# A change to a kernel

A Trainium2 kernel in raw Bass. Each change is traced through the code before it is run; then its result is given, and at the end why.

## The inputs

The reference program's inputs, by name, type and shape:

~~~text
x: float32 [8, 512, 2048]
ctx_4096: float32 [8, 512, 2048]
mask_Bx1x4096_ff1: float32 [8, 1, 2048]
g_xattn: float32 [1]
g_ffn: float32 [1]
L0_xattn_Wq: float32 [256, 512]
L0_xattn_bq: float32 [256]
L0_xattn_Wk: float32 [256, 512]
L0_xattn_bk: float32 [256]
L0_xattn_Wv: float32 [256, 512]
L0_xattn_bv: float32 [256]
L0_xattn_Wo: float32 [512, 256]
L0_xattn_bo: float32 [512]
L0_ffn_router_weight: float32 [64, 2048]
L0_ffn_router_bias: float32 [64]
L0_ffn_expert_bias: float32 [64, 2048]
~~~

## The kernel

This version passes the check below. Parts that the changes do not touch are left out, as marked.

~~~python
from contextlib import ExitStack
import concourse.bass as bass
from concourse import mybir
F32 = mybir.dt.float32
F32R = mybir.dt.float32r
BF16 = mybir.dt.bfloat16
F16 = mybir.dt.float16
ALU = mybir.AluOpType
ACT = mybir.ActivationFunctionType
AX = mybir.AxisListType
NB, D, S = 8, 512, 2048
DT = D // 128
E = 256
H, DH = 8, 32
W = 128
U = 256
NU = S // U
SB = S // 128
NX = 64
EPS = 1e-5
SHIFT = 9.0
BIG = 1e9
QSCALE = 1.0 / float(DH) ** 0.5
def bf16_parts(v):
    import numpy as np
    parts, rest = [], np.float32(v)
    for _ in range(3):
        bits = np.array([rest], np.float32).view(np.uint32)
        bits = (bits + 0x7FFF + ((bits >> 16) & 1)) & np.uint32(0xFFFF0000)
        p = bits.view(np.float32)[0]
        parts.append(float(p))
        rest = np.float32(rest - p)
    return parts
SLOTS = dict(z32=-22, z_hi=-19, z_lo=-18, q=-16, q_hi=-14, q_lo=-13, k=-13, k32=-11, k_hi=-10, k_lo=-9, mk=-22, rows=-20, v=-8, v32=-7, v1=-6, vr=-5, v2=-4, v3=-3, S=0, top=1, exp=2, PT=3, pt_hi=4, pt_lo=5, PV=6, on=7, gelu=39, g2=40, OT=42, ot_hi=43, ot_lo=44, WO=45, x1=46, WO_gap=2, bn2=49, norm2=26, R0=29, R_gap=17, h=0, hT=2, ht_hi=3, ht_lo=4, R=5, L=5, LT=6, c_top=7, c_exp=8, c_w=9, wT=11, wt_hi=12, wt_lo=13, xa=10, mix=14, x2=15, bn1=70, norm1=103)
SIDE = dict(z_lo="gpsimd", k_lo="gpsimd", vr="gpsimd", v3="gpsimd")
class Queues:
    def __init__(self, make):
        self.make, self.sems, self.count = make, {}, {}
        self.list = {e: [] for e in ("sync", "scalar", "vector", "gpsimd", "tensor")}
        self.seen = {e: {} for e in self.list}
    def op(self, eng, sem, fn, *waits, inc=1):
        if sem not in self.sems:
            self.sems[sem], self.count[sem] = self.make(sem), 0
        for name, n in waits:
            if self.seen[eng].get(name, 0) < n:
                self.seen[eng][name] = n
                self.list[eng].append(("wait", name, n))
        self.count[sem] += inc
        self.list[eng].append(("do", fn, sem, inc))
        return sem, self.count[sem]
    def wait(self, eng, *waits):
        for name, n in waits:
            if self.seen[eng].get(name, 0) < n:
                self.seen[eng][name] = n
                self.list[eng].append(("wait", name, n))
    def play(self, eng, e):
        for it in self.list[eng]:
            if it[0] == "wait":
                e.wait_ge(self.sems[it[1]], it[2])
            else:
                it[1](e).then_inc(self.sems[it[2]], it[3])
def gated_block_kernel(nc, x, ctx, mask, g_x, g_f, wqT, wkT, wvT, woT, bq, bk, bv, bo, wrT, rb, eb, out):
    with ExitStack() as st:
        def sb(name, shape, dt=F32):
            return st.enter_context(nc.sbuf_tensor(name, shape, dt))
        def pb(name):
            return st.enter_context(nc.psum_tensor(name, [128, 512], F32))
        Q = Queues(lambda n: st.enter_context(nc.semaphore("s_" + n)))
        op = Q.op
        X = [sb(f"X{i}", [128, DT, S]) for i in range(2)]
        wqk_hi = sb("wqk_hi", [128, DT, 2 * E], F32R)
        wqk_lo = sb("wqk_lo", [128, DT, 2 * E], F32R)
        wv = sb("wv", [128, DT, E])
        wo_hi = sb("wo_hi", [128, 2, D], F32R)
        wo_lo = sb("wo_lo", [128, 2, D], F32R)
        wr2 = sb("wr2", [128, SB, 2 * NX], F32R)
        eb2 = sb("eb2", [128, S], F32R)
        kz_hi = [sb(f"kz_hi{i}", [128, 2, 4, U], F32R) for i in range(2)]
        kz_lo = [sb(f"kz_lo{i}", [128, 2, 4, U], F32R) for i in range(2)]
        z32 = sb("z32", [128, DT, U])
        z_hi = sb("z_hi", [128, DT, U], F32R)
        z_lo = sb("z_lo", [128, DT, U], F32R)
        cx = [sb(f"cx{i}", [128, DT, W]) for i in range(3)]
        q_hi = [sb(f"q_hi{i}", [128, 2, U], F32R) for i in range(2)]
        q_lo = [sb(f"q_lo{i}", [128, 2, U], F32R) for i in range(2)]
        k32 = sb("k32", [128, 2, U])
        k_hi = sb("k_hi", [128, 2, U], F32R)
        k_lo = sb("k_lo", [128, 2, U], F32R)
        NP = 2
        P32 = [sb(f"P32_{i}", [128, 4, W]) for i in range(NP)]
        pt_hi = [sb(f"pt_hi{i}", [128, 4, W], F16) for i in range(2)]
        pt_lo = [sb(f"pt_lo{i}", [128, 4, W], F16) for i in range(2)]
        NV = 3
        NRW = 5
        LATER = -6
        v32 = sb("v32", [128, H, DH])
# ... lines 97 to 99 left out
        ot_hi = sb("ot_hi", [128, 2, U], F32R)
        ot_lo = sb("ot_lo", [128, 2, U], F32R)
        hc = [sb(f"hc{i}", [128, 2, U]) for i in range(2)]
        ht_hi = sb("ht_hi", [128, 2, U], F32R)
        ht_lo = sb("ht_lo", [128, 2, U], F32R)
        rows = [sb(f"rows{i}", [128, U], BF16) for i in range(NRW)]
        mk = [sb(f"mk{i}", [128, U]) for i in range(2)]
# ... lines 107 to 110 left out
        cst = sb("cst", [128, 24])
        bvb = sb("bvb", [128, E])
        rbb = sb("rbb", [128, NX])
# ... lines 114 to 116 left out
        bn2 = sb("bn2", [128, DT, 4, 6])
        mv2 = sb("mv2", [128, DT, 2])
# ... lines 119 to 122 left out
        L = sb("L", [128, U])
        lg = sb("lg", [128, 2, NX])
        lr = sb("lr", [128, 2, NX])
        ex = sb("ex", [128, 2, NX])
        w2 = sb("w2", [128, 2, 2 * NX])
        t8 = sb("t8", [128, 2, 8])
        sc = sb("sc", [128, 2, 8])
        wt_hi = sb("wt_hi", [128, 2, 128], F32R)
        wt_lo = sb("wt_lo", [128, 2, 128], F32R)
        half = sb("half", [128, DT])
        NR = 6
        ring = [pb(f"ring{i}") for i in range(NR)]
        idle = [(i, ()) for i in range(NR)]
        PO = pb("PO")
        PR = pb("PR")
        def take():
            assert idle, "no bank: its readers are queued too late"
            i, w = idle.pop(0)
            return i, ring[i], w
        def give(i, *readers):
            idle.append((i, readers))
        def mm(*parts):
            def fn(e):
                for o, a, b, s0, s1 in parts:
                    last = e.matmul(o, a, b, start=s0, stop=s1)
                return last
            return fn
        def tr(*parts):
            def fn(e):
                for o, a, i in parts:
                    last = e.transpose(o, a, i)
                return last
            return fn
        def f32(ap):
            return ap.bitcast(F32)
        BQ, BK, TG, TF, SH, M05 = 0, 2, 4, 5, 6, 7
        stage = X[1]
        wst = stage[:, 0, :].rearrange("p (k n) -> p k n", k=DT)
        def load(sem, dst, src, *waits):
            return op("sync", sem, lambda e: e.dma_start(dst, src), *waits, inc=16)
        xv = x.rearrange("b (t p) s -> b t p s", p=128)
        ov = out.rearrange("b (t p) s -> b t p s", p=128)
        cv = ctx.rearrange("b (t p) s -> b p t s", p=128)
        mflat = mask.rearrange("b o s -> (b o) s")
        load("w_x", cst[:, TG:TG + 1], g_x[None, :].to_broadcast([128, 1]))
        load("w_x", cst[:, TF:TF + 1], g_f[None, :].to_broadcast([128, 1]))
        load("w_x", cst[:, BQ:BQ + 2], bq)
        t_small = load("w_x", cst[:, BK:BK + 2], bk)
        x_in = [[load(f"x0_{t}", X[0][:, t, :], xv[0, t]) for t in range(DT)]]
        load("w_qk", wst[:, :, 0:E], wqT.rearrange("(k p) n -> p k n", p=128))
        t_qk = load("w_qk", wst[:, :, E:2 * E], wkT.rearrange("(k p) n -> p k n", p=128))
        t_wv = load("w_v", wv[:], wvT.rearrange("(k p) n -> p k n", p=128))
        t_bv = load("w_v", bvb[:], bv[None, :].to_broadcast([128, E]))
        mT = stage[:, 1, 0:128]
        t_mT = load("w_mT", mT, mflat.rearrange("b (w i) -> (b w) i", i=128))
        mneg = stage[:, 1, 640:768]
        wost = stage[:, 1, 1024:2048].rearrange("p (k n) -> p k n", k=2)
        t_wo = load("w_o", wost, woT.rearrange("(k p) n -> p k n", p=128))
        bost = stage[0:6, 2, 0:512]
        t_bo = load("w_bo", bost, bo[None, :].to_broadcast([6, D]))
        t_rb = load("w_rb", rbb[:], rb[None, :].to_broadcast([128, NX]))
        wrst = stage[:, 3, 0:1024].rearrange("p (k n) -> p k n", k=SB)
        t_wr = load("w_r", wrst, wrT.rearrange("(k p) n -> p k n", p=128))
        def G(sem, fn, *w):
            return op("gpsimd", sem, fn, *w)
        def V(sem, fn, *w):
            return op("vector", sem, fn, *w)
        def A(sem, fn, *w):
            return op("scalar", sem, fn, *w)
        def Z(sem, fn, *w):
            return op(SIDE[sem], sem, fn, *w)
        def T(sem, fn, *w):
            return op("tensor", sem, fn, *w)
        a = G("g_set", lambda e: e.memset(ident[:], 0.0))
        t_id = G("g_set", lambda e: e.affine_select(out=ident[:], in_=ident[:], compare_op=ALU.not_equal, fill=1.0,
                                                   base=0, pattern=[[-1, 128]], channel_multiplier=1), a)
        b = G("g_set", lambda e: e.memset(id2[:], 0.0))
        b = G("g_set", lambda e: e.affine_select(out=id2[:], in_=id2[:], compare_op=ALU.not_equal, fill=1.0,
                                                 base=0, pattern=[[-1, NX]], channel_multiplier=1), b)
        t_id2 = G("g_set", lambda e: e.affine_select(out=id2[:], in_=id2[:], compare_op=ALU.not_equal, fill=1.0,
                                                     base=-NX, pattern=[[-1, NX]], channel_multiplier=1), b)
        G("g_set", lambda e: e.memset(half[:], -0.5))
        t_cst = G("g_set", lambda e: e.memset(cst[:, SH:SH + 1], SHIFT))
        t_vone = [G("g_set", lambda e, i=i, k=k: e.memset(vp[i][k][:, :, DH:DH + 1], 1.0 if k == 0 else 0.0))
                  for i in range(NV) for k in range(3)][-1]
        a = V("v_set", lambda e: e.memset(ones3[:], 1.0))
        bz = V("v_set", lambda e: e.memset(bo6[:], 0.0))
        for i in range(NRW):
            t_rz = V("v_set", lambda e, i=i: e.memset(rows[i][:], 0.0))
        a = G("g_set", lambda e: e.affine_select(out=ones3[:], in_=ones3[:], compare_op=ALU.is_ge, fill=0.0,
                                                 base=-6, pattern=[[0, 128]], channel_multiplier=1), a)
        t_ones3 = G("g_set", lambda e: e.affine_select(out=ones3[:], in_=ones3[:], compare_op=ALU.is_ge, fill=0.0,
                                                       base=8, pattern=[[0, 128]], channel_multiplier=-1), a)
        for i in range(2):
            G("g_kz", lambda e, i=i: e.memset(f32(kz_hi[i][:]), 0.0))
            t_kz0 = G("g_kz", lambda e, i=i: e.memset(f32(kz_lo[i][:]), 0.0))
        t_tg = A("a_set", lambda e: e.activation(cst[:, TG:TG + 2], cst[:, TG:TG + 2], ACT.Tanh), t_small)
        t_bq = V("v_set", lambda e: e.tensor_scalar(cst[:, BQ:BQ + 2], cst[:, BQ:BQ + 2], QSCALE, None, ALU.mult), t_small)
        def stats1(b, t, r, xin):
            return V("bn1", lambda e: e.bn_stats(bnst[:, t, r, :], X[b % 2][:, t, r * 512:(r + 1) * 512]), xin)
        def norm1(b, last, free):
            l = ln1[b % 2]
            for t in range(DT):
                v = V("bn1a", lambda e, t=t: e.bn_aggr(mv[:, t, :], bnst[:, t, :, :].rearrange("p a c -> p (a c)")), last, free)
            V("bn1b", lambda e: e.tensor_scalar(l[:, 0, :], mv[:, :, 0], -1.0, None, ALU.mult), v)
            v = V("bn1b", lambda e: e.tensor_scalar(l[:, 1, :], mv[:, :, 1], EPS, None, ALU.add))
            return G("rstd1", lambda e: e.tensor_tensor(l[:, 2, :], l[:, 1, :], half[:], ALU.pow), v)
        for t in range(DT):
            for r in range(4):
                last = stats1(0, t, r, x_in[0][t])
        n1 = {0: norm1(0, last, t_cst)}
        V("v_w", lambda e: e.tensor_scalar(wst[:, :, 0:E], wst[:, :, 0:E], QSCALE, None, ALU.mult), t_qk)
        a = V("v_w", lambda e: e.tensor_copy(wqk_hi[:, :, E:2 * E], wst[:, :, E:2 * E]))
        a = V("v_w", lambda e: e.tensor_copy(wqk_hi[:, :, 0:E], wst[:, :, 0:E]), a)
        t_wqk = V("v_w", lambda e: e.tensor_tensor(wqk_lo[:], wst, f32(wqk_hi[:]), ALU.subtract), a)
        tgr = stage[:, 1, 128:256]
        keep = stage[:, 1, 256:640].bitcast(BF16).rearrange("p (k i) -> p k i", k=6)
        rows_d = nc.dram_tensor("rows_d", (9, 128, 128), BF16, kind="Internal").ap()
        V("v_m", lambda e: e.tensor_scalar(tgr, mT, cst[:, TG:TG + 1], None, ALU.mult), t_mT, t_tg)
        a = V("v_m", lambda e: e.tensor_scalar(mneg, mT, 0.0, 1.0, ALU.is_gt, ALU.subtract))
        for k, part in enumerate(bf16_parts(BIG)):
            V("v_m", lambda e, k=k, part=part: e.tensor_scalar(keep[:, 3 + k, :], mneg, part, None, ALU.mult), a)
        a = V("v_m", lambda e: e.tensor_copy(keep[:, 0, :], tgr), a)
        a = V("v_m", lambda e: e.tensor_tensor(tgr, tgr, keep[:, 0, :], ALU.subtract), a)
        a = V("v_m", lambda e: e.tensor_copy(keep[:, 1, :], tgr), a)
        a = V("v_m", lambda e: e.tensor_tensor(keep[:, 2, :], tgr, keep[:, 1, :], ALU.subtract), a)
        for k0, src in ((0, keep[:, 0:2, :]), (2, keep[:, 0:3, :]), (5, keep[:, 0:1, :]), (6, keep[:, 3:6, :])):
            n = src.shape[1]
            t_keep = load("rows_d", rows_d[k0:k0 + n].rearrange("k p i -> p k i"), src, a)
        i, bank, w = take()
        a = T("setT", lambda e, bank=bank: e.transpose(bank[:, 0:128], mT, ident[:]), t_mT, t_id, *w)
        t_tgm = V("v_m", lambda e, bank=bank: e.tensor_scalar(tgm[:], bank[:, 0:128], cst[:, TG:TG + 1], None, ALU.mult), a, t_tg)
        give(i, t_tgm)
        def load_rows(u):
            free = (st_["WO", u - NRW, 1],) if u >= NRW else (t_keep, t_rz)
            st_["rows", u] = load(f"rows{u % NRW}", rows[u % NRW][0:9, :],
                                  rows_d[:, 2 * u:2 * u + 2, :].rearrange("k w i -> k (w i)"), *free)
        xin = {0: x_in[0]}
        st_ = {}
        def load_ctx(p):
            b, w = divmod(p, S // W)
            i = p % 3
            free = (st_["v", p - 3],) if p >= 3 else ()
            st_["cx", p] = load(f"cx{i}", cx[i][:], cv[b][:, :, w * W:(w + 1) * W], *free)
        def load_mask(u):
            b, c = divmod(u, NU)
            i = u % 2
            free = (st_["k32", u - 2],) if u >= 2 else ()
            t = load(f"mk{i}", mk[i][:], mflat[b:b + 1, c * U:(c + 1) * U].to_broadcast([128, U]), *free)
            st_["mk", u] = G("mk01", lambda e: e.tensor_scalar(mk[i][:], mk[i][:], 0.0, None, ALU.is_gt), t)
        def z_full(u):
            b, c = divmod(u, NU)
            l = ln1[b % 2]
            free = (st_["z_lo", u - 1],) if u else ()
            for t in range(DT):
                z = G("z32", lambda e, t=t: e.tensor_scalar(z32[:, t, :], X[b % 2][:, t, c * U:(c + 1) * U],
                                                            l[:, 0, t:t + 1], l[:, 2, t:t + 1], ALU.add, ALU.mult),
                      n1[b], *free)
            st_["z32", u] = z
        def z_high(u):
            free = (st_["qk", u - 1, 1, 1],) if u else ()
            st_["z_hi", u] = A("z_hi", lambda e: e.activation(z_hi[:], z32[:], ACT.Copy), st_["z32", u], *free)
        def z_low(u):
            free = (st_["qk", u - 1, 1, 1],) if u else ()
            st_["z_lo", u] = Z("z_lo", lambda e: e.tensor_tensor(z_lo[:], z32[:], f32(z_hi[:]), ALU.subtract),
                               st_["z_hi", u], *free)
        def project(u, kind, m):
            if m == 0:
                st_["qkb", u, kind] = take()
            i, bank, w = st_["qkb", u, kind]
            parts = []
            n = 0
            for t in range(DT):
                cols = slice(kind * E + m * 128, kind * E + (m + 1) * 128)
                for a_, z_ in ((wqk_hi, z_hi), (wqk_lo, z_hi), (wqk_hi, z_lo)):
                    parts.append((bank[:, m * U:(m + 1) * U], a_[:, t, cols], z_[:, t, :], n == 0, n == 3 * DT - 1))
                    n += 1
            st_["qk", u, kind, m] = T("qk", mm(*parts), st_["z_hi", u], st_["z_lo", u], t_wqk, *w)
        def q_high(u):
            i, bank, _ = st_["qkb", u, 0]
            free = (st_["S", 4 * (u - 2) + 3],) if u >= 2 else ()
            for m in range(2):
                st_["q_hi", u] = A("q_hi", lambda e, m=m: e.activation(
                    q_hi[u % 2][:, m, :], bank[:, m * U:(m + 1) * U], ACT.Identity, bias=cst[:, BQ + m:BQ + m + 1]),
                    st_["qk", u, 0, 1], t_bq, *free)
        def q_low(u):
            i, bank, _ = st_["qkb", u, 0]
            free = (st_["S", 4 * (u - 2) + 3],) if u >= 2 else ()
            for m in range(2):
                l = V("q_lo", lambda e, m=m: e.scalar_tensor_tensor(
                    out=q_lo[u % 2][:, m, :], in0=bank[:, m * U:(m + 1) * U], scalar=cst[:, BQ + m:BQ + m + 1],
                    in1=f32(q_hi[u % 2][:, m, :]), op0=ALU.add, op1=ALU.subtract), st_["q_hi", u], t_bq, *free)
            give(i, l)
            st_["q", u] = (st_["q_hi", u], l)
        def k_full(u):
            i, bank, _ = st_["qkb", u, 1]
            free = (st_["k_lo", u - 1],) if u else ()
            for m in range(2):
                v = V("k32", lambda e, m=m: e.scalar_tensor_tensor(
                    out=k32[:, m, :], in0=bank[:, m * U:(m + 1) * U], scalar=cst[:, BK + m:BK + m + 1], in1=mk[u % 2][:],
                    op0=ALU.add, op1=ALU.mult), st_["qk", u, 1, 1], st_["mk", u], *free)
            give(i, v)
            st_["k32", u] = v
        def k_spread(u, n, src, dst, tok):
            free = (st_["S", 4 * (u - 2) + 3],) if u >= 2 else (t_kz0,)
            for g in range(4):
                q = load(f"kz{u % 2}_{n}", f32(dst[32 * g:32 * g + 32, :, g, :]), f32(src[32 * g:32 * g + 32, :, :]),
                         tok, *free)
            st_["kz", u, n] = q
        def k_high(u):
            free = (st_["kz", u - 1, 0],) if u else ()
            h = A("k_hi", lambda e: e.activation(k_hi[:], k32[:], ACT.Copy), st_["k32", u], *free)
            st_["k_hi", u] = h
            k_spread(u, 0, k_hi, kz_hi[u % 2], h)
        def k_low(u):
            free = (st_["kz", u - 1, 1],) if u else ()
            l = Z("k_lo", lambda e: e.tensor_tensor(k_lo[:], k32[:], f32(k_hi[:]), ALU.subtract), st_["k_hi", u],
                  st_["k32", u], *free)
            st_["k_lo", u] = l
            k_spread(u, 1, k_lo, kz_lo[u % 2], l)
        def v_mm(p):
            i, bank, w = take()
            c = cx[p % 3]
            st_["v", p] = T("v", mm(*[(bank[:, 0:E], c[:, k, :], wv[:, k, :], k == 0, k == DT - 1) for k in range(DT)]),
                            st_["cx", p], t_wv, *w)
            st_["vb", p] = i, bank
            if p + 3 < 2 * TU:
                load_ctx(p + 3)
        def v_full(p):
            i, bank = st_["vb", p]
            prev = (st_["v3", p - 1],) if p else ()
            a = V("v32", lambda e: e.tensor_tensor(v32[:], bank[:, 0:E].rearrange("p (h d) -> p h d", h=H),
                                                   bvb[:].rearrange("p (h d) -> p h d", h=H), ALU.add),
                  st_["v", p], t_bv, *prev)
            give(i, a)
            st_["v32", p] = a
        def v_1(p):
            free = (st_["PV", 2 * (p - NV) + 1],) if p >= NV else (t_vone,)
            st_["v1", p] = A("v1", lambda e: e.activation(vp[p % NV][0][:, :, 0:DH], v32[:], ACT.Copy), st_["v32", p], *free)
        def v_r(p):
            st_["vr", p] = Z("vr", lambda e: e.tensor_tensor(v32[:], v32[:], vp[p % NV][0][:, :, 0:DH], ALU.subtract),
                             st_["v1", p], st_["v32", p])
        def v_2(p):
            st_["v2", p] = A("v2", lambda e: e.activation(vp[p % NV][1][:, :, 0:DH], v32[:], ACT.Copy), st_["vr", p])
        def v_3(p):
            st_["v3", p] = Z("v3", lambda e: e.tensor_tensor(vp[p % NV][2][:, :, 0:DH], v32[:], vp[p % NV][1][:, :, 0:DH],
                                                             ALU.subtract), st_["v2", p], st_["vr", p], st_["v1", p])
        def scores(s):
# ... lines 371 to 381 left out
            st_["Sb", s] = i, o
        def top(s):
            i, o = st_["Sb", s]
            m = mx[:, s % 4, :]
            v = V("mx", lambda e: e.tensor_reduce(m, o, AX.X, ALU.max), st_["S", s])
            free = (st_["PT", s - NP],) if s >= NP else ()
            v = V("sub", lambda e: e.tensor_tensor(P32[s % NP][:], o, m.unsqueeze(2).to_broadcast([128, 4, W]),
                                                   ALU.subtract), v, *free)
            give(i, v)
            st_["sub", s] = v
        def expo(s):
            P = P32[s % NP]
            st_["exp", s] = A("exp", lambda e: e.activation(P[:], P[:], ACT.Exp, bias=cst[:, SH:SH + 1]), st_["sub", s], t_cst)
        def turn_p(s):
            i, bank, fr = take()
            P = P32[s % NP]
            st_["PT", s] = T("PT", tr(*[(bank[:, h * W:(h + 1) * W], P[:, h, :], ident[:]) for h in range(4)]),
                             st_["exp", s], t_id, *fr)
            st_["PTb", s] = i, bank[:].rearrange("p (h j) -> p h j", h=4)
        def p_high(s):
            i, o = st_["PTb", s]
            free = (st_["PV", s - 2],) if s >= 2 else ()
            st_["pt_hi", s] = A("pt_hi", lambda e: e.activation(pt_hi[s % 2][:], o, ACT.Copy), st_["PT", s], *free)
        def p_low(s):
            i, o = st_["PTb", s]
            free = (st_["PV", s - 2],) if s >= 2 else ()
            l = V("pt_lo", lambda e: e.tensor_tensor(pt_lo[s % 2][:], o, pt_hi[s % 2][:], ALU.subtract),
                  st_["pt_hi", s], *free)
            give(i, l)
            st_["pt_lo", s] = l
# ... lines 412 to 426 left out
        def divide(p):
            o = PO[:, 0:H * (DH + 1)].rearrange("p (h d) -> p h d", h=H)
            u, w = divmod(p, 2)
            r = rc[:, p % 2, :].unsqueeze(2)
            v = V("rc", lambda e: e.reciprocal(r, o[:, :, DH:DH + 1]), st_["PV", 2 * p + 1])
            od = o32[u % 4][:, w, :].rearrange("p (h d) -> p h d", h=H)
            free = (st_["OT", u - 4],) if u >= 4 else ()
            st_["on", p] = V("on", lambda e: e.tensor_tensor(od, o[:, :, 0:DH], r.to_broadcast([128, H, DH]), ALU.mult),
                             v, *free)
        def gelu(u):
            o = oo[u // 2 % 2]
            st_["gelu", u] = st_["gelu", u + 1] = A("gelu", lambda e: e.activation(o[:], o[:], ACT.Gelu),
                                                    st_["on", 2 * u + 3])
        def scale_o(u):
            o = o32[u % 4]
            for w in range(2):
                p = 2 * u + w
                st_["g2", u] = G("g2", lambda e, w=w, p=p: e.tensor_scalar(o[:, w, :], o[:, w, :], tgm[:, p:p + 1], None,
                                                                          ALU.mult), st_["gelu", u], t_tgm)
        def turn_o(u):
            i, bank, fr = take()
            st_["OT", u] = T("OT", tr(*[(bank[:, m * U + w * W:m * U + (w + 1) * W],
                                         o32[u % 4][:, w, m * 128:(m + 1) * 128], ident[:])
                                        for m in range(2) for w in range(2)]), st_["g2", u], t_id, *fr)
            st_["OTb", u] = i, bank[:].rearrange("p (m i) -> p m i", m=2)
        def o_high(u):
            i, o = st_["OTb", u]
            free = (st_["WO", u - 1, 1],) if u else ()
            st_["ot_hi", u] = A("ot_hi", lambda e: e.activation(ot_hi[:], o, ACT.Copy), st_["OT", u], *free)
        def o_low(u):
            i, o = st_["OTb", u]
            free = (st_["WO", u - 1, 1],) if u else ()
            l = V("ot_lo", lambda e: e.tensor_tensor(ot_lo[:], o, f32(ot_hi[:]), ALU.subtract), st_["ot_hi", u], *free)
            give(i, l)
            st_["ot_lo", u] = l
        def project_out(u, j):
            b, c = divmod(u, NU)
            i, bank, fr = take()
            parts = []
            for n in range(2):
                t = 2 * j + n
                o = bank[:, n * U:(n + 1) * U]
                cols = slice(t * 128, (t + 1) * 128)
                parts.append((o, bo6[:, cols], rows[u % NRW][:], True, False))
                for m in range(2):
                    for q_, (a, z) in enumerate(((wo_hi, ot_hi), (wo_lo, ot_hi), (wo_hi, ot_lo))):
                        parts.append((o, a[:, m, cols], z[:, m, :], False, m == 1 and q_ == 2))
            st_["WO", u, j] = T("WO", mm(*parts), st_["ot_hi", u], st_["ot_lo", u], st_["rows", u], t_bo6, t_wos, *fr)
            st_["WOb", u, j] = i, bank[:].rearrange("p (n i) -> p n i", n=2)
        def add_x(u, j):
            b, c = divmod(u, NU)
            i, o = st_["WOb", u, j]
            xs = X[b % 2][:, 2 * j:2 * j + 2, c * U:(c + 1) * U]
            v = V("x1", lambda e: e.tensor_tensor(xs, xs, o, ALU.add), st_["WO", u, j])
            give(i, v)
            st_["x1", u, j] = v
        def stats2(b, r):
            for t in range(DT):
                st_["bn2", b] = V("bn2", lambda e, t=t: e.bn_stats(bn2[:, t, r, :], X[b % 2][:, t, r * 512:(r + 1) * 512]),
                                  st_["x1", b * NU + 2 * r + 1, 1], *((st_["mv2", b - 1],) if b else ()))
        def norm2(b):
            for t in range(DT):
                v = V("mv2", lambda e, t=t: e.bn_aggr(mv2[:, t, :], bn2[:, t, :, :].rearrange("p a c -> p (a c)")),
                      st_["bn2", b])
            st_["mv2", b] = v
            free = (st_["ac", b - 1, 1],) if b else ()
            V("ln2", lambda e: e.tensor_scalar(ln2[:, 0, :], mv2[:, :, 0], -1.0, None, ALU.mult), v, *free)
            v = V("ln2", lambda e: e.tensor_scalar(ln2[:, 1, :], mv2[:, :, 1], EPS, None, ALU.add))
            st_["ln2", b] = G("rstd2", lambda e: e.tensor_tensor(ln2[:, 2, :], ln2[:, 1, :], half[:], ALU.pow), v)
        def r_full(b, j, c):
            n = (b * 2 + j) * NU + c
            free = (st_["hT", n - 2],) if n >= 2 else ()
            for q_ in range(2):
                t = 2 * j + q_
                st_["h", n] = G("h", lambda e, q_=q_, t=t: e.tensor_scalar(
                    hc[n % 2][:, q_, :], X[b % 2][:, t, c * U:(c + 1) * U], ln2[:, 0, t:t + 1], ln2[:, 2, t:t + 1],
                    ALU.add, ALU.mult), st_["ln2", b], *free)
        def r_turn(b, j, c):
            n = (b * 2 + j) * NU + c
            i, bank, fr = take()
            st_["hT", n] = T("hT", tr(*[(bank[:, a * U + q_ * 128:a * U + (q_ + 1) * 128],
                                         hc[n % 2][:, q_, a * 128:(a + 1) * 128], ident[:])
                                        for a in range(2) for q_ in range(2)]), st_["h", n], t_id, *fr)
            st_["hTb", n] = i, bank[:].rearrange("p (a i) -> p a i", a=2)
        def r_high(b, j, c):
            n = (b * 2 + j) * NU + c
            i, o = st_["hTb", n]
            free = (st_["R", n - 1],) if n else ()
            st_["ht_hi", n] = A("ht_hi", lambda e: e.activation(ht_hi[:], o, ACT.Copy), st_["hT", n], *free)
        def r_low(b, j, c):
            n = (b * 2 + j) * NU + c
            i, o = st_["hTb", n]
            free = (st_["R", n - 1],) if n else ()
            l = V("ht_lo", lambda e: e.tensor_tensor(ht_lo[:], o, f32(ht_hi[:]), ALU.subtract), st_["ht_hi", n], *free)
            give(i, l)
            st_["ht_lo", n] = l
        def r_mm(b, j, c):
            n = (b * 2 + j) * NU + c
            parts = []
            for a in range(2):
                for q_, z in enumerate((ht_hi, ht_lo)):
                    parts.append((PR[:, 0:U], wr2[:, 2 * c + a, :], z[:, a, :], c == 0 and a == 0 and q_ == 0,
                                  c == NU - 1 and a == 1 and q_ == 1))
            free = (st_["L", b * 2 + j - 1],) if c == 0 and n else ()
            st_["R", n] = T("R", mm(*parts), st_["ht_hi", n], st_["ht_lo", n], t_wrs, *free)
        def c_logits(b, j):
            n = b * 2 + j
            free = (st_["LT", n - 1],) if n else ()
            st_["L", n] = A("L", lambda e: e.activation(L[:], PR[:, 0:U], ACT.Copy), st_["R", n * NU + NU - 1], *free)
        def c_turn(b, j):
            n = b * 2 + j
            i, bank, fr = take()
            st_["LT", n] = T("LT", mm(*[(bank[:, q_ * NX:(q_ + 1) * NX], L[:, q_ * 128:(q_ + 1) * 128], id2[:], True, True)
                                        for q_ in range(2)]), st_["L", n], t_id2, *fr)
            st_["LTb", n] = i, bank[:, 0:2 * NX].rearrange("p (q x) -> p q x", q=2)
        def c_top(b, j):
            n = b * 2 + j
            i, o = st_["LTb", n]
# ... lines 545 to 555 left out
            st_["sel", n] = V("top", lambda e: e.tensor_tensor(lr[:], lr[:], lg[:], ALU.not_equal), v3)
        def c_exp(b, j):
            n = b * 2 + j
            for q_ in range(2):
                st_["ex", n] = A("ex", lambda e, q_=q_: e.activation(ex[:, q_, :], lg[:, q_, :], ACT.Exp,
                                                                     bias=sc[:, q_, 0:1], accum_out=sc[:, q_, 1:2]),
                                 st_["neg", n], *((st_["w2", n - 1],) if n else ()))
        def c_weights(b, j):
            n = b * 2 + j
            free = (st_["wT", n - 1],) if n else ()
            v3 = V("top", lambda e: e.tensor_tensor(ex[:], ex[:], lr[:], ALU.mult), st_["ex", n], st_["sel", n])
            v4 = V("top", lambda e: e.reciprocal(sc[:, :, 3:4], sc[:, :, 1:2]))
            v3 = V("top", lambda e: e.tensor_reduce(sc[:, :, 2:3], ex[:], AX.X, ALU.add), v3)
            v4 = V("top", lambda e: e.tensor_scalar(sc[:, :, 4:5], sc[:, :, 3:4], cst[:, TF:TF + 1], None, ALU.mult), v4, t_tg)
# ... lines 570 to 574 left out
            v6 = V("top", lambda e: e.tensor_tensor(sc[:, :, 5:6], sc[:, :, 2:3], sc[:, :, 4:5], ALU.mult), v3, v4)
            v6 = V("top", lambda e: e.tensor_tensor(sc[:, :, 5:6], sc[:, :, 5:6], ln2[:, 2, 2 * j:2 * j + 2].unsqueeze(2),
                                                    ALU.mult), v6, st_["ln2", b])
            V("top", lambda e: e.tensor_scalar(sc[:, :, 6:7], sc[:, :, 5:6], 1.0, None, ALU.add), v6)
            st_["ac", b, j] = V("top", lambda e: e.tensor_tensor(sc[:, :, 7:8], sc[:, :, 5:6],
                                                                 ln2[:, 0, 2 * j:2 * j + 2].unsqueeze(2), ALU.mult), v6)
        def w_turn(b, j):
            n = b * 2 + j
            i, bank, fr = take()
            st_["wT", n] = T("wT", tr(*[(bank[:, q_ * 128:(q_ + 1) * 128], w2[:, q_, :], ident[:]) for q_ in range(2)]),
                             st_["w2", n], t_id, *fr)
            st_["wTb", n] = i, bank[:, 0:256].rearrange("p (q t) -> p q t", q=2)
        def w_high(b, j):
            n = b * 2 + j
            i, o = st_["wTb", n]
            free = (st_["mix", n - 1],) if n else ()
            st_["wt_hi", n] = A("wt_hi", lambda e: e.activation(wt_hi[:], o, ACT.Copy), st_["wT", n], *free)
        def w_low(b, j):
            n = b * 2 + j
            i, o = st_["wTb", n]
            free = (st_["mix", n - 1],) if n else ()
            l = V("wt_lo", lambda e: e.tensor_tensor(wt_lo[:], o, f32(wt_hi[:]), ALU.subtract), st_["wt_hi", n], *free)
            give(i, l)
            st_["wt_lo", n] = l
        def scale_x(b, t):
            j, q_ = divmod(t, 2)
            xs = X[b % 2][:, t, :]
            st_["xa", b, t] = G("xa", lambda e: e.tensor_scalar(xs, xs, sc[:, q_, 6:7], sc[:, q_, 7:8], ALU.mult, ALU.add),
                                st_["ac", b, j], st_["h", (b * 2 + j) * NU + NU - 1])
        def mix(b, t, c):
            n, q_ = b * 2 + t // 2, t % 2
            i, bank, fr = take()
            cols = slice(c * 512, (c + 1) * 512)
            st_["mix", n] = T("mix", mm((bank[:], wt_hi[:, q_, :], eb2[:, cols], True, False),
                                        (bank[:], wt_lo[:, q_, :], eb2[:, cols], False, True)),
                              st_["wt_hi", n], st_["wt_lo", n], t_ebs, *fr)
            st_["mixb", b, t, c] = i, bank, st_["mix", n]
        def add_mix(b, t, c):
            i, bank, tok = st_["mixb", b, t, c]
            xs = X[b % 2][:, t, c * 512:(c + 1) * 512]
            v = V("x2", lambda e: e.tensor_tensor(xs, xs, bank[:], ALU.add), tok, st_["xa", b, t])
            give(i, v)
            if c == 3:
                st_["out", b, t] = load(f"out{t}", ov[b, t], X[b % 2][:, t, :], v)
                if b + 2 < NB:
                    xin.setdefault(b + 2, []).append(
                        load(f"x{b % 2}_{t}", X[b % 2][:, t, :], xv[b + 2, t], st_["out", b, t]))
        def input_stats(b, t, r):
            st_["s1", b] = stats1(b, t, r, xin[b][t])
        def input_norm(b):
            n1[b] = norm1(b, st_["s1", b], n1[b - 1])
        TU = NB * NU
        plan = []
        def at(slot, fn, *args, late=0):
            plan.append((slot, late, len(plan), fn, args))
        C = SLOTS
        for u in range(TU):
            o = 16 * u
            at(o + C["rows"], load_rows, u)
            at(o + C["z32"], z_full, u)
            at(o + C["z_hi"], z_high, u)
            at(o + C["z_lo"], z_low, u)
            for m in range(2):
                at(o + C["q"] + m, project, u, 0, m)
                at(o + C["k"] + m, project, u, 1, m)
            at(o + C["q_hi"], q_high, u)
            at(o + C["q_lo"], q_low, u)
            at(o + C["k32"], k_full, u)
            at(o + C["k_hi"], k_high, u)
            at(o + C["k_lo"], k_low, u)
            if u >= 2:
                at(o + C["mk"], load_mask, u)
            for w in range(2):
                p = 2 * u + w
                for n, (d, f) in enumerate((("v", v_mm), ("v32", v_full), ("v1", v_1), ("vr", v_r), ("v2", v_2), ("v3", v_3))):
                    at(o + 8 * w + C[d], f, p)
                at(o + 8 * w + 4 + C["on"], divide, p)
            for k in range(4):
                s = 4 * u + k
                for d, f in (("S", scores), ("top", top), ("exp", expo), ("PT", turn_p), ("pt_hi", p_high),
                             ("pt_lo", p_low), ("PV", weigh)):
                    at(o + 4 * k + C[d], f, s)
            if u % 2 == 0:
                at(o + C["gelu"], gelu, u)
            if u % 2:
                o -= 8
            for d, f in (("g2", scale_o), ("OT", turn_o), ("ot_hi", o_high), ("ot_lo", o_low)):
                at(o + C[d], f, u)
            for j in range(2):
                at(o + C["WO"] + C["WO_gap"] * j, project_out, u, j)
                at(o + C["x1"] + C["WO_gap"] * j, add_x, u, j)
            if u % 2:
                at(o + C["bn2"], stats2, u // NU, (u % NU) // 2)
        for b in range(NB):
            o = 128 * (b + 1)
            at(o + C["norm2"], norm2, b)
            for j in range(2):
                q = o + C["R0"] + C["R_gap"] * j
                for c in range(NU):
                    for d, f in (("h", r_full), ("hT", r_turn), ("ht_hi", r_high), ("ht_lo", r_low), ("R", r_mm)):
                        at(q + 2 * c + C[d], f, b, j, c)
                q += 16
                for d, f in (("L", c_logits), ("LT", c_turn), ("c_top", c_top), ("c_exp", c_exp), ("c_w", c_weights),
                             ("wT", w_turn), ("wt_hi", w_high), ("wt_lo", w_low)):
                    at(q + C[d], f, b, j)
                for q_ in range(2):
                    at(q + C["xa"] + 3 * q_, scale_x, b, 2 * j + q_)
                    for c in range(4):
                        at(q + C["mix"] + 4 * q_ + c, mix, b, 2 * j + q_, c)
                        at(q + C["x2"] + 4 * q_ + c, add_mix, b, 2 * j + q_, c)
            if b:
                o = 128 * (b - 1)
                for t in range(DT):
                    for r in range(4):
                        at(o + C["bn1"] + 8 * t + 2 * r, input_stats, b, t, r)
                at(o + C["norm1"], input_norm, b)
        for p in range(3):
            load_ctx(p)
        load_mask(0)
        load_mask(1)
        todo = sorted(plan, key=lambda x: x[:3])
        first = [x for x in todo if x[0] < LATER]
        for slot, late, n, fn, args in first:
            fn(*args)
        a = A("a_w", lambda e: e.activation(wo_hi[:], wost, ACT.Copy), t_wo)
        t_wos = V("v_w", lambda e: e.tensor_tensor(wo_lo[:], wost, f32(wo_hi[:]), ALU.subtract), a)
        a = A("a_w", lambda e: e.activation(wr2[:, :, 0:NX], wrst, ACT.Copy), t_wr)
        t_wrs = V("v_w", lambda e: e.tensor_tensor(wr2[:, :, NX:2 * NX], wrst, f32(wr2[:, :, 0:NX]), ALU.subtract), a)
        bp = [stage[0:6, 3, 1024 + 256 * k:1280 + 256 * k].bitcast(BF16) for k in range(3)]
        a = V("v_w", lambda e: e.tensor_copy(bp[0], bost), t_bo)
        a = V("v_w", lambda e: e.tensor_tensor(bost, bost, bp[0], ALU.subtract), a)
        a = V("v_w", lambda e: e.tensor_copy(bp[1], bost), a)
        a = V("v_w", lambda e: e.tensor_tensor(bp[2], bost, bp[1], ALU.subtract), a)
        for r, k in enumerate((0, 0, 1, 1, 0, 2)):
            t_bo6 = load("bo6", bo6[r:r + 1, :], bp[k][r:r + 1, :], a, bz)
        ebst = stage[:, 2, :]
        load("w_eb", ebst[0:NX, :], eb, t_bo6)
        t_eb = load("w_eb", ebst[NX:128, :], eb)
        a = A("a_w", lambda e: e.activation(eb2[:], ebst, ACT.Copy), t_eb)
        t_ebs = V("v_w", lambda e: e.tensor_tensor(eb2[NX:128, :], ebst[NX:128, :], f32(eb2[NX:128, :]), ALU.subtract), a)
        for t in range(DT):
            xin.setdefault(1, []).append(load(f"x1_{t}", X[1][:, t, :], xv[1, t], t_ebs, t_tgm, t_keep, t_wos, t_wrs, t_wqk))
        for slot, late, n, fn, args in todo[len(first):]:
            fn(*args)
        Q.wait("sync", *[st_["out", NB - 1, t] for t in range(DT)])
        block = st.enter_context(nc.Block())
        @block.sync
        def _(e):
            Q.play("sync", e)
        @block.scalar
        def _(e):
            Q.play("scalar", e)
        @block.vector
        def _(e):
            Q.play("vector", e)
        @block.gpsimd
        def _(e):
            Q.play("gpsimd", e)
        @block.tensor
        def _(e):
            Q.play("tensor", e)
def kernel(x, ctx_4096, mask_Bx1x4096_ff1, g_xattn, g_ffn, L0_xattn_Wq, L0_xattn_bq, L0_xattn_Wk, L0_xattn_bk,
# ... lines 737 to 741 left out
    def c(a):
        return np.ascontiguousarray(np.asarray(a))
    arrays = {
        "x": c(x), "ctx": c(ctx_4096), "mask": c(mask_Bx1x4096_ff1), "g_x": c(g_xattn), "g_f": c(g_ffn),
        "wqT": c(np.asarray(L0_xattn_Wq).T), "wkT": c(np.asarray(L0_xattn_Wk).T), "wvT": c(np.asarray(L0_xattn_Wv).T),
        "woT": c(np.asarray(L0_xattn_Wo).T),
        "bq": c(np.asarray(L0_xattn_bq).reshape(2, 128).T), "bk": c(np.asarray(L0_xattn_bk).reshape(2, 128).T),
        "bv": c(L0_xattn_bv), "bo": c(L0_xattn_bo),
        "wrT": c(np.asarray(L0_ffn_router_weight).T), "rb": c(L0_ffn_router_bias), "eb": c(L0_ffn_expert_bias),
    }
    nc = bacc.Bacc("TRN2", target_bir_lowering=False, num_devices=1, dynamic_dma_scratch_size=1024)
    args = [nc.dram_tensor("in_" + n, a.shape, mybir.dt.from_np(a.dtype), kind="ExternalInput").ap()
            for n, a in arrays.items()]
    args.append(nc.dram_tensor("out_y", (NB, D, S), F32, kind="ExternalOutput").ap())
# ... lines 756 to 759 left out
~~~

## The check

Each version is built for the chip and then run in the instruction-level simulator with its race detector on. The run must end, and the outputs must be finite and agree with the reference within bounds. A version can fail by a data race, a semaphore race, a deadlock, NaN or inf, wrong values, a read of memory that it has not written, or a refusal by the build. The simulator fills memory that was never written with NaN and refuses most reads of bytes that still belong to an earlier tile. The race detector takes semaphore waits and drains, with what follows from them, as order. Queue order serves between TensorE's matmuls and transposes, except in the row-tile case below; on another engine it does not order a compute instruction's write after an earlier compute instruction's read, whatever the distance. It also counts as data races, when nothing orders them, two engines on one PSUM bank and 32-partition quadrant, reads included; two matmuls from different row tiles of one tiling mode into one bank and quadrant; and two Pool instructions in which different Q7 cores both read or both write the same 16 partitions, the cores being counted from each operand's start partition. A wait on an engine's compute instruction covers its earlier compute instructions. Most reads of SBUF or PSUM bytes last written under another tensor's name are refused, padding included.

## Change 1, to the kernel above

~~~diff
--- before.py
+++ after.py
@@ -31,7 +31,7 @@
         parts.append(float(p))
         rest = np.float32(rest - p)
     return parts
-SLOTS = dict(z32=-22, z_hi=-19, z_lo=-18, q=-16, q_hi=-14, q_lo=-13, k=-13, k32=-11, k_hi=-10, k_lo=-9, mk=-22, rows=-20, v=-8, v32=-7, v1=-6, vr=-5, v2=-4, v3=-3, S=0, top=1, exp=2, PT=3, pt_hi=4, pt_lo=5, PV=6, on=7, gelu=39, g2=40, OT=42, ot_hi=43, ot_lo=44, WO=45, x1=46, WO_gap=2, bn2=49, norm2=26, R0=29, R_gap=17, h=0, hT=2, ht_hi=3, ht_lo=4, R=5, L=5, LT=6, c_top=7, c_exp=8, c_w=9, wT=11, wt_hi=12, wt_lo=13, xa=10, mix=14, x2=15, bn1=70, norm1=103)
+SLOTS = dict(z32=-22, z_hi=-19, z_lo=-18, q=-16, q_hi=-14, q_lo=-13, k=-13, k32=-11, k_hi=-10, k_lo=-9, mk=-22, mkb=-17, rows=-20, v=-8, v32=-7, v1=-6, vr=-5, v2=-4, v3=-3, S=0, top=1, exp=2, PT=3, pt_hi=4, pt_lo=5, PV=6, on=7, gelu=39, g2=40, OT=42, ot_hi=43, ot_lo=44, WO=45, x1=46, WO_gap=2, bn2=49, norm2=26, R0=29, R_gap=17, h=0, hT=2, ht_hi=3, ht_lo=4, R=5, L=5, LT=6, c_top=7, c_exp=8, c_w=9, wT=11, wt_hi=12, wt_lo=13, xa=10, mix=14, x2=15, bn1=70, norm1=103)
 SIDE = dict(z_lo="gpsimd", k_lo="gpsimd", vr="gpsimd", v3="gpsimd")
 class Queues:
     def __init__(self, make):
@@ -164,25 +164,6 @@
         ov = out.rearrange("b (t p) s -> b t p s", p=128)
         cv = ctx.rearrange("b (t p) s -> b p t s", p=128)
         mflat = mask.rearrange("b o s -> (b o) s")
-        load("w_x", cst[:, TG:TG + 1], g_x[None, :].to_broadcast([128, 1]))
-        load("w_x", cst[:, TF:TF + 1], g_f[None, :].to_broadcast([128, 1]))
-        load("w_x", cst[:, BQ:BQ + 2], bq)
-        t_small = load("w_x", cst[:, BK:BK + 2], bk)
-        x_in = [[load(f"x0_{t}", X[0][:, t, :], xv[0, t]) for t in range(DT)]]
-        load("w_qk", wst[:, :, 0:E], wqT.rearrange("(k p) n -> p k n", p=128))
-        t_qk = load("w_qk", wst[:, :, E:2 * E], wkT.rearrange("(k p) n -> p k n", p=128))
-        t_wv = load("w_v", wv[:], wvT.rearrange("(k p) n -> p k n", p=128))
-        t_bv = load("w_v", bvb[:], bv[None, :].to_broadcast([128, E]))
-        mT = stage[:, 1, 0:128]
-        t_mT = load("w_mT", mT, mflat.rearrange("b (w i) -> (b w) i", i=128))
-        mneg = stage[:, 1, 640:768]
-        wost = stage[:, 1, 1024:2048].rearrange("p (k n) -> p k n", k=2)
-        t_wo = load("w_o", wost, woT.rearrange("(k p) n -> p k n", p=128))
-        bost = stage[0:6, 2, 0:512]
-        t_bo = load("w_bo", bost, bo[None, :].to_broadcast([6, D]))
-        t_rb = load("w_rb", rbb[:], rb[None, :].to_broadcast([128, NX]))
-        wrst = stage[:, 3, 0:1024].rearrange("p (k n) -> p k n", k=SB)
-        t_wr = load("w_r", wrst, wrT.rearrange("(k p) n -> p k n", p=128))
         def G(sem, fn, *w):
             return op("gpsimd", sem, fn, *w)
         def V(sem, fn, *w):
@@ -193,6 +174,46 @@
             return op(SIDE[sem], sem, fn, *w)
         def T(sem, fn, *w):
             return op("tensor", sem, fn, *w)
+        st_ = {}
+        def load_ctx(p):
+            b, w = divmod(p, S // W)
+            i = p % 3
+            free = (st_["v", p - 3],) if p >= 3 else ()
+            st_["cx", p] = load(f"cx{i}", cx[i][:], cv[b][:, :, w * W:(w + 1) * W], *free)
+        def load_mask(u):
+            b, c = divmod(u, NU)
+            i = u % 2
+            free = (st_["k32", u - 2],) if u >= 2 else ()
+            st_["mkl", u] = load(f"mk{i}", mk[i][:], mflat[b:b + 1, c * U:(c + 1) * U].to_broadcast([128, U]), *free)
+        def mask_bits(u):
+            i = u % 2
+            st_["mk", u] = G("mk01", lambda e: e.tensor_scalar(mk[i][:], mk[i][:], 0.0, None, ALU.is_gt), st_["mkl", u])
+        load("w_x", cst[:, TG:TG + 1], g_x[None, :].to_broadcast([128, 1]))
+        load("w_x", cst[:, TF:TF + 1], g_f[None, :].to_broadcast([128, 1]))
+        load("w_x", cst[:, BQ:BQ + 2], bq)
+        t_small = load("w_x", cst[:, BK:BK + 2], bk)
+        x_in = [[load(f"x0_{t}", X[0][:, t, :], xv[0, t]) for t in range(DT)]]
+        for u in range(2):
+            load_mask(u)
+        load("w_qk", wst[:, :, 0:E], wqT.rearrange("(k p) n -> p k n", p=128))
+        t_qk = load("w_qk", wst[:, :, E:2 * E], wkT.rearrange("(k p) n -> p k n", p=128))
+        t_wv = load("w_v", wv[:], wvT.rearrange("(k p) n -> p k n", p=128))
+        t_bv = load("w_v", bvb[:], bv[None, :].to_broadcast([128, E]))
+        mT = stage[:, 1, 0:128]
+        t_mT = load("w_mT", mT, mflat.rearrange("b (w i) -> (b w) i", i=128))
+        mneg = stage[:, 1, 640:768]
+        for p in range(3):
+            load_ctx(p)
+        wost = stage[:, 1, 1024:2048].rearrange("p (k n) -> p k n", k=2)
+        t_wo = load("w_o", wost, woT.rearrange("(k p) n -> p k n", p=128))
+        bost = hc[0][0:6].rearrange("p a n -> p (a n)")
+        t_bo = load("w_bo", bost, bo[None, :].to_broadcast([6, D]))
+        t_rb = load("w_rb", rbb[:], rb[None, :].to_broadcast([128, NX]))
+        wrst = stage[:, 3, 0:1024].rearrange("p (k n) -> p k n", k=SB)
+        t_wr = load("w_r", wrst, wrT.rearrange("(k p) n -> p k n", p=128))
+        ebst = stage[:, 2, :]
+        load("w_eb", ebst[0:NX, :], eb)
+        t_eb = load("w_eb", ebst[NX:128, :], eb)
         a = G("g_set", lambda e: e.memset(ident[:], 0.0))
         t_id = G("g_set", lambda e: e.affine_select(out=ident[:], in_=ident[:], compare_op=ALU.not_equal, fill=1.0,
                                                    base=0, pattern=[[-1, 128]], channel_multiplier=1), a)
@@ -258,18 +279,6 @@
             st_["rows", u] = load(f"rows{u % NRW}", rows[u % NRW][0:9, :],
                                   rows_d[:, 2 * u:2 * u + 2, :].rearrange("k w i -> k (w i)"), *free)
         xin = {0: x_in[0]}
-        st_ = {}
-        def load_ctx(p):
-            b, w = divmod(p, S // W)
-            i = p % 3
-            free = (st_["v", p - 3],) if p >= 3 else ()
-            st_["cx", p] = load(f"cx{i}", cx[i][:], cv[b][:, :, w * W:(w + 1) * W], *free)
-        def load_mask(u):
-            b, c = divmod(u, NU)
-            i = u % 2
-            free = (st_["k32", u - 2],) if u >= 2 else ()
-            t = load(f"mk{i}", mk[i][:], mflat[b:b + 1, c * U:(c + 1) * U].to_broadcast([128, U]), *free)
-            st_["mk", u] = G("mk01", lambda e: e.tensor_scalar(mk[i][:], mk[i][:], 0.0, None, ALU.is_gt), t)
         def z_full(u):
             b, c = divmod(u, NU)
             l = ln1[b % 2]
@@ -495,7 +504,7 @@
             st_["ln2", b] = G("rstd2", lambda e: e.tensor_tensor(ln2[:, 2, :], ln2[:, 1, :], half[:], ALU.pow), v)
         def r_full(b, j, c):
             n = (b * 2 + j) * NU + c
-            free = (st_["hT", n - 2],) if n >= 2 else ()
+            free = (st_["hT", n - 2],) if n >= 2 else (t_bos,)
             for q_ in range(2):
                 t = 2 * j + q_
                 st_["h", n] = G("h", lambda e, q_=q_, t=t: e.tensor_scalar(
@@ -644,6 +653,7 @@
             at(o + C["k_lo"], k_low, u)
             if u >= 2:
                 at(o + C["mk"], load_mask, u)
+            at(o + C["mkb"], mask_bits, u)
             for w in range(2):
                 p = 2 * u + w
                 for n, (d, f) in enumerate((("v", v_mm), ("v32", v_full), ("v1", v_1), ("vr", v_r), ("v2", v_2), ("v3", v_3))):
@@ -688,10 +698,6 @@
                     for r in range(4):
                         at(o + C["bn1"] + 8 * t + 2 * r, input_stats, b, t, r)
                 at(o + C["norm1"], input_norm, b)
-        for p in range(3):
-            load_ctx(p)
-        load_mask(0)
-        load_mask(1)
         todo = sorted(plan, key=lambda x: x[:3])
         first = [x for x in todo if x[0] < LATER]
         for slot, late, n, fn, args in first:
@@ -704,12 +710,9 @@
         a = V("v_w", lambda e: e.tensor_copy(bp[0], bost), t_bo)
         a = V("v_w", lambda e: e.tensor_tensor(bost, bost, bp[0], ALU.subtract), a)
         a = V("v_w", lambda e: e.tensor_copy(bp[1], bost), a)
-        a = V("v_w", lambda e: e.tensor_tensor(bp[2], bost, bp[1], ALU.subtract), a)
+        t_bos = a = V("v_w", lambda e: e.tensor_tensor(bp[2], bost, bp[1], ALU.subtract), a)
         for r, k in enumerate((0, 0, 1, 1, 0, 2)):
             t_bo6 = load("bo6", bo6[r:r + 1, :], bp[k][r:r + 1, :], a, bz)
-        ebst = stage[:, 2, :]
-        load("w_eb", ebst[0:NX, :], eb, t_bo6)
-        t_eb = load("w_eb", ebst[NX:128, :], eb)
         a = A("a_w", lambda e: e.activation(eb2[:], ebst, ACT.Copy), t_eb)
         t_ebs = V("v_w", lambda e: e.tensor_tensor(eb2[NX:128, :], ebst[NX:128, :], f32(eb2[NX:128, :]), ALU.subtract), a)
         for t in range(DT):
~~~

### Trace

1. The diff, hunk by hunk.
 - SLOTS gains `mkb=-17`.
 - The start loads move below G/V/A/Z/T. `st_`, `load_ctx` and `load_mask` move up, and `load_mask` splits into a load (`mkl`) and `mask_bits` (`mk01`).
 - `load_mask(0..1)` and `load_ctx(0..2)` are issued among the weight loads (semaphores `mk0`, `mk1`, `cx0..2`).
 - `bost` moves from `stage[0:6, 2, 0:512]` to `hc[0][0:6]`.
 - `ebst = stage[:, 2, :]` and its two `w_eb` loads move to the start and lose the wait on `t_bo6`.
 - `r_full` takes `t_bos` for n < 2.
 - `mask_bits` is planned for every u, and the late ctx and mask calls go.
 - `t_bos` names the last `bp[2]` subtract, and the late `w_eb` loads go.

2. Mask split. Does the compare always sit between its load and its reader? For u=0 the load is at the start, `mask_bits` at slot -17 and `k_full` at -11. For u=1 the slots are -1 and 5. For u=2 the load is at 10, the compare at 15, `k_full` at 21. For u=63 they are 986, 991 and 997. The load waits on `st_["k32", u - 2]`, queued at 16(u-2)-11, which is -11 for u=2 and so before slot 10. `mk01` waits on `st_["mkl", u]`, and `k_full` waits on `st_["mk", u]`. Each `mk{i}` semaphore has one load in flight, because the next load waits on a k32 that itself followed the compare. Ordered.

3. Names at definition and call time. `load_ctx` uses `cv` and `cx`, and `load_mask` uses `mflat`, `mk` and `NU`, all existing before the first call. `mask_bits` uses `G`, defined just above it. `TU` is read only by `v_mm`, which runs from the plan. `t_bos` is assigned after the `first` batch. `r_full` first runs at slot 128+29+0 = 157, far above LATER = -6, so the closure finds it. Nothing undefined.

4. `bost` in `hc[0]`. Shape: `hc[0]` is [128, 2, 256], so rows 0:6 flattened give [6, 512], which matches `bo[None, :].to_broadcast([6, D])`. The DMA writes it, and the vector copies and subtracts read and rewrite it, with `a` waits between them. These are SBUF operands starting at partition 0, as are the `bp` slices. The later overwrite is `r_full` at n=0, on gpsimd, with `free = (t_bos,)`. `t_bos` is the last reader of `bost`, and a wait on it covers the earlier vector instructions. n=1 uses `hc[1]`. `r_turn` reads all 128 partitions only after both h writes. Ordered and fully written.

5. Early `ebst`. Does anything else live in `stage[:, 2, :]`? Row 0 holds `wst`. Row 1 holds `mT`, `tgr`, `keep`, `mneg` and `wost`. Row 3 holds `wrst` in 0:1024 and `bp` in 1024:1792. With `bost` gone, row 2 holds `ebst` alone. The two loads raise `w_eb` to 32, and `t_eb` is 32, so the activation sees both halves landed. The load itself needs no wait.

6. What did the removed wait order besides `ebst` against `bost`? In the old code `load("w_eb", ebst[0:NX, :], eb, t_bo6)` made sync wait until all six bo6 DMAs had landed (6 × 16 = 96). These DMAs are `load("bo6", bo6[r:r + 1, :], bp[k][r:r + 1, :], a, bz)`, and they read `bp[k]`, which is `stage[0:6, 3, 1024 + 256 * k:1280 + 256 * k]`. `stage` is X[1]. So sync could only go on to the x1 loads after those reads were done.

7. The writer of the same bytes is `load(f"x1_{t}", X[1][:, t, :], xv[1, t], t_ebs, t_tgm, t_keep, t_wos, t_wrs, t_wqk)`. At t=3 it writes all of X[1][:, 3, :], columns 1024:1792 of partitions 0 to 5 included. Is bo6 reached through any of those six tokens?
 - `t_ebs` is a vector op waiting on the scalar copy of `ebst`, which waits on `t_eb`, now an unconditional start load. It follows `t_bos` on the vector queue, which covers the writes of `bp` but not the DMA reads of it.
 - `t_tgm` is a vector op after the mask transpose.
 - `t_keep` is the `rows_d` loads, issued before bo6.
 - `t_wos` and `t_wrs` are vector ops on `wost` and `wrst`; `t_wqk` is the earlier subtract of `wst`.
 None waits on bo6.

8. Does another instruction put a bo6 wait on sync in between? `Q.op` adds waits only from the tuple given. On sync the sequence is six bo6 loads, each waiting on `a` and `bz`, then four x1 loads. The printed user of `t_bo6` is `project_out`, on the tensor queue, queued later, from slot 45. The left-out bodies of `scores` and `weigh` are played after the x1 loads, so no line there can stand between. `c_top`, `c_weights` and `kernel` likewise do not bear on it.

9. Could both DMAs being on sync order them? The Trainium skill's DMA page says that a DMA copy is spread over up to 16 engines and that nothing orders DMAs across those engines. Only the completion semaphore orders them. Within one engine's ring it gives a reading guarantee when a later descriptor completes, but a one-partition bo6 row and the 128-partition x1_3 load need not put the affected bytes on the same engine. The check's order also comes from semaphore waits. The pair, read of `bp[k][r]` and write of X[1][r, 3, ...], stays unordered. In effect `bo6` could receive x data instead of the bias parts.

10. Remaining places. Start loads on sync carry no waits, so moving them cannot block. Later ctx loads wait on `v` of p-3 as before. Each `cx{i}` semaphore has one load in flight. Space grows by nothing. Gpsimd gets the compare later, after its own load, so no cycle arises. The first `mk01` waits only on a start load.

11. Weighing. The mask split, the move to `hc[0]` and the early `ebst` all close on their waits. The one open place is the lost `t_bo6` ordering between the bo6 reads of `bp` and the x1_3 load over the same bytes. It is missing on every schedule, so a data race is forecast. Wrong values from a late read are only possible and would come second.

Verdict before the run: it fails with a data race (chance of passing: 4 in 100).

### Result

The version failed with a data race.

~~~text
RaceCondition: Single-core race (core 0)
WRITE(X1) without proper synchronization with prior op READ(X1) that updates s_bo6 to 16, but this WRITE only waited on s_bo6 >= 0. Both are SDMA packets (numbered per (queue, engine) ring, over the whole run, in the order their producers registered them): prior is packets on HWDGE queue of SP (qSPDynamicHW) engines 0,1,2,3,4,5,6,7,8,9,10,11,12,13,14,15 (#38 on engine 0); current is packets on HWDGE queue of SP (qSPDynamicHW) engines 0,1,2,3,4,5,6,7,8,9,10,11,12,13,14,15 (#47 on engine 0): the two DMAs spray these bytes over their engines differently (or the simulator does not know which engin [cut]
Prior Instruction I-98 :  SP DMACopy wait:S[s_v_w]>=10 out=[dt.bfloat16@bo6_set:[[512, 1], [32, 16], [1, 32]]] in=[dt.bfloat16@X1_set+14336:[[16384, 1], [32, 16], [1, 32]]] queue=qSPDynamicHW mode=Copy oob_is_err=True cce_op=AluOpType.bypass single_packet=False ant_dge_precooked=False  update:S[s_bo6]+=16
Current Instruction I-109 :  SP DMACopy out=[dt.float32@X1_set+6144:[[8192, 128], [1, 2048]]] in=[dt.float32@in_x_set+1835008:[[2048, 128], [1, 2048]]] queue=qSPDynamicHW mode=Copy oob_is_err=True cce_op=AluOpType.bypass single_packet=False ant_dge_precooked=True  update:S[s_x1_3]+=16
~~~

## Trying a fix

Steps 6 to 9 found this fault. I-98 is the first bo6 load, reading bp[0] at X1_set+14336; I-109 is x1_3, writing from X1_set+6144, with s_bo6 waited only to 0. The x1 loads need t_bo6, count 96; early ebst loads do not.

~~~diff
--- before.py
+++ after.py
@@ -717,5 +717,5 @@
         t_ebs = V("v_w", lambda e: e.tensor_tensor(eb2[NX:128, :], ebst[NX:128, :], f32(eb2[NX:128, :]), ALU.subtract), a)
         for t in range(DT):
-            xin.setdefault(1, []).append(load(f"x1_{t}", X[1][:, t, :], xv[1, t], t_ebs, t_tgm, t_keep, t_wos, t_wrs, t_wqk))
+            xin.setdefault(1, []).append(load(f"x1_{t}", X[1][:, t, :], xv[1, t], t_ebs, t_tgm, t_keep, t_wos, t_wrs, t_wqk, t_bo6))
         for slot, late, n, fn, args in todo[len(first):]:
             fn(*args)
~~~

Sync now waits for s_bo6 at 96 before x1_0, so all six bo6 reads of bp are complete before x1_3 overwrites them. The six loads wait only on earlier vector work, and the original kernel held sync at the same count, so no deadlock is expected. No memory is added. The remaining risk is a later fault hidden by this race, in the mask split or the reuse of hc[0]; both appear ordered by their waits. Chance of passing: 94 in 100.

The patched version passed the check.

The run confirms that the added wait closes the race, and no other fault shows in the simulator; it was not run on a chip. The patch cures the fault and keeps every part of the change. "The x1 loads need t_bo6" is too wide: only t = 3 overwrites `bp`. The wait also holds back the other three, so their overlap with the bo6 loads is given up; a wait at t = 3 alone would serve.

## Why change 1 failed

The deciding rule is from the Trainium skill's DMA page: DMAs across the 16 engines are unordered, and the completion semaphore is the order. Before the change, the late `w_eb` load's wait on `t_bo6` held sync until the reads of `bp` were done, and so put the `x1` loads queued behind it after those reads. By that page a chip has the hazard too: `bo6` could take x data in place of bias parts (not run).

The trace in hindsight. Steps 6 and 7 decided it, and they hold: the dropped `t_bo6` wait had also guarded the reads of `bp`, and the six tokens of the x1 load were followed one by one. Step 9 rested on the right rule, that separate SDMA engines are not ordered, and the message names its pair. The patched version's pass shows that, in the simulator, the mask split, `bost` in `hc[0]` and the early `ebst` together raise no fault; no run tested them one by one. Step 8 needed no left-out line, since those functions are queued after the x1 loads. Step 3 is wrong that `TU` is read only by `v_mm`: `for u in range(TU)` reads it too, but below its definition, so the finding that nothing is undefined stands.

To carry over. When a load is moved earlier and drops a wait, list which later instructions on that queue relied on the wait, and check that each overwrite of a staging buffer is ordered after the DMAs that read it. Where the packets may be on different rings, a wait on the full completion count of those DMAs, made directly, earlier on the issuing queue, or through other waits, gives that order. Within one ring a later packet's write already comes after an earlier packet's read.
